# A change to a kernel

A Trainium2 kernel in raw Bass. Each change is traced through the code before it is run; then its result is given, and at the end why.

## The inputs

From the reference program:

~~~python
kernel_name = 'mk_prb_d1_jaxref_r8_bd2c1e'
~~~

The reference program's inputs, by name, type and shape:

~~~text
L0_attn_resid_stream: float32 [8, 256, 128]
L0_attn_attn_mask: int32 [2, 256]
L0_attn_W_q: float32 [16, 128, 64]
L0_attn_W_k: float32 [16, 128, 64]
L0_attn_W_v: float32 [16, 128, 64]
L0_attn_W_o: float32 [16, 64, 128]
L0_attn_b_q: float32 [16, 64]
L0_attn_b_k: float32 [16, 64]
L0_attn_b_v: float32 [16, 64]
L0_attn_b_o: float32 [128]
L0_attn_ln_w: float32 [128]
L0_attn_ln_b: float32 [128]
L0_ffn_W1: float32 [512, 128]
L0_ffn_b1: float32 [512]
L0_ffn_W2: float32 [128, 512]
L0_ffn_b2: float32 [128]
~~~

## The kernel

This version passes the check below. Parts that the changes do not touch are left out, as marked.

~~~python
import numpy as np
import concourse.bass as bass
from concourse import mybir
from contextlib import ExitStack
F32 = mybir.dt.float32
F32R = mybir.dt.float32r
ACT = mybir.ActivationFunctionType
ALU = mybir.AluOpType
AX = mybir.AxisListType
P = 128
B, S, D = 8, 256, 128
H, E = 16, 64
FF = 512
EPS = 1e-5
PAIRS = H // 2
TILES = S // P
NT = B * TILES
# ... lines 18 to 37 stand in the diff
    out = []
    for b in range(-1, B + 1):
        n = 0
        for i in range(PAIRS):
            for kind, index, off in UNITS[i]:
                if 0 <= b + off < B:
                    out.append((b, i, kind, index, b + off, n % 2))
                n += 1
    return out
ALL = all_units()
WHERE = {(u[2], u[3], u[4]): n for n, u in enumerate(ALL)}
# ... lines 49 to 53 left out
def same_bank_before(n):
    return next((m for m in range(n - 1, -1, -1) if ALL[m][5] == ALL[n][5]), None)
COPIES_PER_BATCH = {w: sum(COPIER[k] == w for u in UNITS for k, _, _ in u) for w in ("act", "dve")}
def attention_ffn_kernel(nc, resid, attn_mask, w_q, w_k, w_v, w_o, b_q, b_k, b_v, b_o, ln_w, ln_b,
                         w1, b1, w2, b2, out):
    ctx = ExitStack()
    with ctx:
        def sb(name, shape, dt=F32):
            return ctx.enter_context(nc.sbuf_tensor(name, shape, dt))
        def sem(name):
            return ctx.enter_context(nc.semaphore(name))
        ident = sb("ident", [P, P])
        ones = sb("ones", [P, P])
        tri = sb("tri", [P, 2, P])
        wq_raw = sb("wq_raw", [P, H * E])
        wk_raw = sb("wk_raw", [P, H * E])
        wv_raw = sb("wv_raw", [P, H * E])
        raw = {"q": wq_raw, "k": wk_raw, "v": wv_raw}
        whi = {n: sb(f"w{n}_hi", [P, H * E], F32R) for n in "qkv"}
        wlo = {n: sb(f"w{n}_lo", [P, H * E], F32R) for n in "qkv"}
        wo = sb("wo", [P, PAIRS, D])
        w1_raw = sb("w1_raw", [P, FC, D])
        w2_raw = sb("w2_raw", [D, FF])
        w_abs = sb("w_abs", [P, FF])
        w_below = sb("w_below", [P, FF])
        w1_tern = sb("w1_tern", [P, FC, D])
        w2_tern = sb("w2_tern", [D, FF])
        w1T = sb("w1T", [D, FC, P], F32R)
        w2T = sb("w2T", [P, FC, D])
        abs_sum = sb("abs_sum", [P, 2])
        thr = sb("thr", [P, 2])
        nthr = sb("nthr", [P, 2])
        NVEC = 2 * PAIRS + 2 + FC
        vec_rows = sb("vec_rows", [NVEC, P])
        vecs = sb("vecs", [P, NVEC])
        BQ, BK, LW, LB, B1 = 0, PAIRS, 2 * PAIRS, 2 * PAIRS + 1, 2 * PAIRS + 2
        bv_all = sb("bv_all", [P, H * E])
        bo_all = sb("bo_all", [P, D])
        b2_all = sb("b2_all", [P, D])
# ... lines 93 to 106 stand in the diff
        xnT_lo = sb("xnT_lo", [D, S], F32R)
        x2T = sb("x2T", [D, S])
        x2T_hi = sb("x2T_hi", [D, S], F32R)
        x2T_lo = sb("x2T_lo", [D, S], F32R)
        qT = sb("qT", [P, PAIRS, S])
        kT = sb("kT", [P, PAIRS, S])
        v = sb("v", [P, TILES, H * E])
        hT = sb("hT", [P, FC, S])
        zT = sb("zT", [P, PAIRS, S])
        out_sb = sb("out_sb", [P, TILES, D])
        W = S + P
        prob = sb("prob", [P, NP_BUF, 2, W])
        pT_wide = sb("pT_wide", [P, NPT_BUF, 2, S])
        pT_narrow = sb("pT_narrow", [P, NPT_BUF, 2, P])
        row_max = sb("row_max", [P, NP_BUF, 4])
        neg_max = sb("neg_max", [P, NP_BUF, 4])
        row_sum = sb("row_sum", [P, NP_BUF, 4])
        inv_sum = sb("inv_sum", [P, NP_BUF, 4])
        s_ps = ctx.enter_context(nc.psum_tensor("s_ps", [P, 2, 2, 512], F32))
        ptw_ps = ctx.enter_context(nc.psum_tensor("ptw_ps", [P, 2, S], F32))
        ptn_ps = ctx.enter_context(nc.psum_tensor("ptn_ps", [P, 512], F32))
        m_ps = [ctx.enter_context(nc.psum_tensor(f"m_ps{n}", [P, 512], F32)) for n in range(2)]
        x_in = [sem("x_in0"), sem("x_in1")]
        w_in = {n: sem(f"w{n}_in") for n in "qkv"}
        wo_in = sem("wo_in")
        w12_in = sem("w12_in")
        vec_in = sem("vec_in")
        bias_in = sem("bias_in")
        consts = sem("consts")
        pool_chain = sem("pool_chain")
        dve_chain = sem("dve_chain")
        act_chain = sem("act_chain")
# ... lines 139 to 145 stand in the diff
        abs_total = sem("abs_total")
        tern_ready = sem("tern_ready")
        w1T_ready = sem("w1T_ready")
        w2T_ready = sem("w2T_ready")
        ffn_w_ready = sem("ffn_w_ready")
        res_ready = sem("res_ready")
        norm_ready = sem("norm_ready")
        scores_ready = sem("scores_ready")
        max_ready = sem("max_ready")
        exp_done = sem("exp_done")
        inv_ready = sem("inv_ready")
        prob_ready = sem("prob_ready")
        ptw_ready = sem("ptw_ready")
        ptn_ready = sem("ptn_ready")
        ptw_copied = sem("ptw_copied")
        ptn_copied = sem("ptn_copied")
        units_ready = sem("units_ready")
        act_copied = sem("act_copied")
        dve_copied = sem("dve_copied")
# ... lines 165 to 170 stand in the diff
        out_done = sem("out_done")
        def at(b, rep, value, per_batch):
            return value if isinstance(b, int) else b * per_batch + (value - rep * per_batch)
        def wait(eng, s, b, rep, value, per_batch):
            if value > 0:
                eng.wait_ge(s, at(b, rep, value, per_batch))
        def wait_slot(eng, s, b, rep, slot):
            wait(eng, s, b, rep, PAIRS * rep + slot + 1, PAIRS)
        def wait_unit(eng, b, rep, n):
            wait(eng, units_ready, b, rep, units_done(n), PER_BATCH)
        def wait_copy(eng, b, rep, n):
            who, value = copies_done(n)
            wait(eng, copied[who], b, rep, value, COPIES_PER_BATCH[who])
        def slot_units(rep, i):
            return [(n, u) for n, u in enumerate(ALL) if u[0] == rep and u[1] == i]
        def batches(eng, body):
            for b in range(-1, REGULAR):
                body(b, b)
            with eng.Fori(REGULAR, B - 1) as b:
                body(b, REGULAR)
            body(B - 1, B - 1)
# ... lines 192 to 199 stand in the diff
            x_v = resid.rearrange("b (t p) d -> p (b t) d", p=P)
            sp.dma_start(x_all[:, 0:TILES, :], x_v[:, 0:TILES, :]).then_inc(x_in[0], 16)
# ... lines 202 to 210 stand in the diff
                    return
                wait_copy(sp, b, rep, WHERE["o", 1, rep - 1])
                sp.dma_start(out_v[b - 1], out_sb[:, :, :]).then_inc(out_done, 16)
            batches(sp, body)
            sp.wait_ge(out_done, 16 * B)
        @block.gpsimd
        def _(pool):
# ... lines 218 to 251 stand in the diff
            act.dma_start(vec_rows[BQ:BQ + PAIRS, :], b_q.rearrange("(p two) e -> p (two e)", two=2)).then_inc(vec_in, 16)
            act.dma_start(vec_rows[BK:BK + PAIRS, :], b_k.rearrange("(p two) e -> p (two e)", two=2)).then_inc(vec_in, 16)
# ... lines 254 to 278 stand in the diff
                if kind in "qk":
                    wait_unit(act, b, rep, n)
                    dst, col = (qT, BQ + index) if kind == "q" else (kT, BK + index)
                    nc.scalar.activation(dst[:, index, :], m[:, 0:S], ACT.Identity,
                                         bias=vecs[:, col:col + 1]).then_inc(act_copied, 1)
                elif kind == "f":
                    wait_unit(act, b, rep, n)
                    nc.scalar.activation(hT[:, index, :], m[:, 0:S], ACT.Relu,
                                         bias=vecs[:, B1 + index:B1 + index + 1]).then_inc(act_copied, 1)
                elif kind == "x" and index == "n":
                    wait_unit(act, b, rep, n)
                    nc.scalar.activation(xnT_hi[:, :], m[:, 0:S], ACT.Copy).then_inc(xnhi_ready, 1)
                elif kind == "x":
# ... lines 292 to 328 stand in the diff
                    act.wait_ge(w2T_ready, 1)
# ... lines 330 to 337 stand in the diff
            count = [0]
            def link(ins):
# ... lines 340 to 376 stand in the diff
                                        ALU.subtract).then_inc(w_lo_done, 1)
            def ternary(w, dst, n):
# ... lines 379 to 394 stand in the diff
                    wait(dve, xnhi_ready, b, rep, ub + 1, 1)
                    nc.vector.tensor_tensor(xnT_lo[:, :], m[:, 0:S], xnT_hi[:, :].bitcast(F32), ALU.subtract)\
                        .then_inc(dve_copied, 1)
                elif kind == "x":
                    wait(dve, x2_ready, b, rep, ub + 1, 1)
                    nc.vector.tensor_copy(x2T_hi[:, :], x2T[:, :]).then_inc(x2hi_ready, 1)
                    wait(dve, x2hi_ready, b, rep, ub + 1, 1)
                    nc.vector.tensor_tensor(x2T_lo[:, :], x2T[:, :], x2T_hi[:, :].bitcast(F32), ALU.subtract)\
                        .then_inc(dve_copied, 1)
                elif kind == "z":
                    wait_unit(dve, b, rep, n)
                    nc.vector.tensor_copy(zT[:, index, :], m[:, 0:S]).then_inc(dve_copied, 1)
                elif kind == "o":
                    wait_unit(dve, b, rep, n)
                    if index == 0:
                        wait(dve, out_done, b, rep, 16 * (rep - 1), 16)
                    row = (b - 1) * TILES + index
# ... lines 412 to 456 stand in the diff
            pe.wait_ge(consts, 3)
            pe.wait_ge(vec_in, 16 * 5)
            nc.tensor.transpose(ptn_ps[:, 0:NVEC], vec_rows[:, :], ident[0:NVEC, 0:NVEC]).then_inc(vecs_T, 1)
            def split_product(dst, lhs_hi, lhs_lo, rhs_hi, rhs_lo):
                nc.tensor.matmul(dst, lhs_lo, rhs_hi, start=True, stop=False)
                nc.tensor.matmul(dst, lhs_hi, rhs_lo, start=False, stop=False)
                return nc.tensor.matmul(dst, lhs_hi, rhs_hi, start=False, stop=True)
            def unit(n, u, b, rep):
                _, i, kind, index, ub, bank = u
                m = m_ps[bank]
                before = same_bank_before(n)
                if before is not None:
                    wait_copy(pe, b, rep, before)
# ... lines 470 to 483 stand in the diff
                    nc.tensor.matmul(m[:, 0:S], w1T[:, index, :], xnT_lo[:, :], start=True, stop=False)
                    last = nc.tensor.matmul(m[:, 0:S], w1T[:, index, :], xnT_hi[:, :], start=False, stop=True)
                elif kind == "x":
                    if index == "n":
                        wait(pe, norm_ready, b, rep, ub + 1, 1)
                    src = xn_cur if index == "n" else xh_cur
                    for t in range(TILES):
                        last = nc.tensor.transpose(m[:, t * P:t * P + P], src[:, t, :], ident[:, :])
                elif kind == "o":
                    if rep == 1 and index == 0:
                        pe.wait_ge(wo_in, 16)
                    if index == 0:
                        wait_copy(pe, b, rep, WHERE["f", FC - 1, ub])
                        wait_copy(pe, b, rep, WHERE["z", PAIRS - 1, ub])
                    toks = slice(index * P, index * P + P)
                    for c in range(FC):
                        nc.tensor.matmul(m[:, 0:D], hT[:, c, toks], w2T[:, c, :], start=(c == 0), stop=False)
                    for p in range(PAIRS):
                        last = nc.tensor.matmul(m[:, 0:D], zT[:, p, toks], wo[:, p, :], start=False, stop=(p == PAIRS - 1))
# ... lines 503 to 510 stand in the diff
                        nc.tensor.matmul(m[h * E:h * E + E, 0:S], v[:, 0, cols], pT_wide[:, j, h, :],
                                         start=True, stop=False)
                    for h in range(2):
                        cols = slice((2 * index + h) * E, (2 * index + h) * E + E)
                        last = nc.tensor.matmul(m[h * E:h * E + E, P:S], v[:, 1, cols], pT_narrow[:, j, h, :],
                                                start=False, stop=True)
                last.then_inc(units_ready, 1)
            def scores(b, rep, i):
                wait_copy(pe, b, rep, WHERE["k", i, rep])
                wait_slot(pe, exp_done, b, rep, i - 2)
                for part in range(2):
                    for h in range(2):
                        rows = slice(h * E, h * E + E)
                        bank = s_ps[:, i % 2, h, :]
                        if part == 0:
                            nc.tensor.matmul(bank[:, 0:S], qT[rows, i, P:S], kT[rows, i, :], start=True, stop=True)
                        else:
# ... lines 528 to 559 stand in the diff
                    last.then_inc(w1T_ready, 1)
                    for c in range(FC):
# ... lines 562 to 567 stand in the diff
        "L0_ffn_W1", "L0_ffn_b1", "L0_ffn_W2", "L0_ffn_b2"]
def kernel(**inputs):
    import concourse.bacc as bacc
    from concourse.bass_utils import run_bass_kernel_spmd
    nc = bacc.Bacc("TRN2", target_bir_lowering=False, num_devices=1)
# ... lines 573 to 577 left out
    args.append(nc.dram_tensor("out", (B, S, D), F32, kind="ExternalOutput").ap())
# ... lines 579 to 581 left out
~~~

## The check

Each version is built for the chip and then run in the instruction-level simulator with its race detector on. The run must end, and the outputs must be finite and agree with the reference within bounds. A version can fail by a data race, a semaphore race, a deadlock, NaN or inf, wrong values, a read of memory that it has not written, or a refusal by the build. The simulator fills memory that was never written with NaN and refuses most reads of bytes that still belong to an earlier tile.

## Change 1, to the kernel above

~~~diff
--- before.py
+++ after.py
@@ -18,20 +18,27 @@
 FC = FF // P
 SCALE = E ** -0.5
 MASKED = -3.0e38
-LAG = 2
+LAG_T = 2
+LAG_Z = 3
 NP_BUF = 4
 NPT_BUF = 2
+LN_SLOTS = (0, 1, 2, 3, 5)
 REGULAR = 2
-UNITS = [
-    [("q", 2, 0), ("k", 2, 0), ("v", (0, 1), 0), ("z", 6, -1)],
-    [("q", 3, 0), ("k", 3, 0), ("z", 7, -1)],
-    [("q", 4, 0), ("k", 4, 0), ("o", 0, -1), ("o", 1, -1), ("z", 0, 0)],
-    [("q", 5, 0), ("k", 5, 0), ("v", (1, 0), 0), ("f", 0, 0), ("z", 1, 0)],
-    [("q", 6, 0), ("k", 6, 0), ("v", (1, 1), 0), ("f", 1, 0), ("z", 2, 0)],
-    [("q", 7, 0), ("k", 7, 0), ("f", 2, 0), ("f", 3, 0), ("x", "n", 1), ("x", "h", 1), ("z", 3, 0)],
-    [("q", 0, 1), ("k", 0, 1), ("z", 4, 0)],
-    [("q", 1, 1), ("k", 1, 1), ("v", (0, 0), 1), ("z", 5, 0)],
-]
+def slot_plan(i):
+    pair = (i + 1) % PAIRS
+    late = (i - LAG_Z) % PAIRS
+    ahead = int(i + 1 >= PAIRS)
+    first = {3: [("o", 1, -1)]}.get(i, [])
+    extra = {0: [("v", (0, 0), 0)],
+             1: [("v", (0, 1), 0)],
+             2: [("o", 0, -1)],
+             4: [("v", (1, 0), 0), ("f", 0, 0)],
+             5: [("v", (1, 1), 0), ("f", 1, 0), ("f", 2, 0)],
+             6: [("f", 3, 0), ("x", "n", 1), ("x", "h", 1)]}.get(i, [])
+    return ["scores", ("q", pair, ahead), "turn_wide", ("k", pair, ahead), "turn_narrow",
+            *first, ("z", late, 0 if i >= LAG_Z else -1), *extra]
+PLAN = [slot_plan(i) for i in range(PAIRS)]
+UNITS = [[u for u in steps if not isinstance(u, str)] for steps in PLAN]
 COPIER = {"q": "act", "k": "act", "v": "dve", "f": "act", "x": "dve", "o": "dve", "z": "dve"}
 PER_BATCH = sum(len(u) for u in UNITS)
 def all_units():
@@ -93,14 +100,11 @@
         bias_out = sb("bias_out", [P, D])
         x_all = sb("x_all", [P, NT, D])
         x_res = sb("x_res", [P, NT, D])
-        xn_all = sb("xn_all", [P, NT, D])
-        stats = sb("stats", [P, NT, 6])
-        mv1 = sb("mv1", [P, NT, 2])
-        mv2 = sb("mv2", [P, NT, 2])
-        veps = sb("veps", [P, NT])
-        std = sb("std", [P, NT])
-        r1 = sb("r1", [P, NT])
-        r2 = sb("r2", [P, NT])
+        stats = sb("stats", [P, TILES, 6])
+        mv = [sb(f"mv{n}", [P, TILES, 2]) for n in range(2)]
+        veps = [sb(f"veps{n}", [P, TILES]) for n in range(2)]
+        rstd = [sb(f"rstd{n}", [P, TILES]) for n in range(2)]
+        power = sb("power", [P, TILES])
         xn_cur = sb("xn_cur", [P, TILES, D])
         xh_cur = sb("xh_cur", [P, TILES, D])
         xnT_hi = sb("xnT_hi", [D, S], F32R)
@@ -139,7 +143,10 @@
         w_hi_done = sem("w_hi_done")
         w_lo_done = sem("w_lo_done")
         var_ready = sem("var_ready")
-        std_ready = sem("std_ready")
+        rstd_ready = sem("rstd_ready")
+        stats_done = sem("stats_done")
+        mv_done = sem("mv_done")
+        xn_done = sem("xn_done")
         vecs_T = sem("vecs_T")
         vecs_ready = sem("vecs_ready")
         abs_ready = sem("abs_ready")
@@ -165,6 +172,7 @@
         copied = {"act": act_copied, "dve": dve_copied}
         xnhi_ready = sem("xnhi_ready")
         x2_ready = sem("x2_ready")
+        wv_lo_done = sem("wv_lo_done")
         x2hi_ready = sem("x2hi_ready")
         masked = sem("masked")
         maxed = sem("maxed")
@@ -192,8 +200,8 @@
             body(B, B)
         def has_scores(rep):
             return 0 <= rep < B
-        def has_tail(rep, i):
-            return 0 <= PAIRS * rep + i - LAG < PAIRS * B
+        def has_pair(rep, i):
+            return 0 <= PAIRS * rep + i < PAIRS * B
         block = ctx.enter_context(nc.Block())
         @block.sync
         def _(sp):
@@ -202,9 +210,15 @@
             for n, w in (("q", w_q), ("k", w_k)):
                 sp.dma_start(raw[n][:, :].rearrange("d (h e) -> d h e", h=H),
                              w.rearrange("h d e -> d h e")).then_inc(w_in[n], 16)
+            sp.dma_start(w1_raw[:, :, :], w1.rearrange("(c p) d -> p c d", p=P)).then_inc(w12_in, 16)
+            sp.dma_start(w2_raw[:, :], w2).then_inc(w12_in, 16)
+            sp.dma_start(wv_raw[:, :].rearrange("d (h e) -> d h e", h=H),
+                         w_v.rearrange("h d e -> d h e")).then_inc(w_in["v"], 16)
             sp.dma_start(x_all[:, TILES:NT, :], x_v[:, TILES:NT, :]).then_inc(x_in[1], 16)
+            sp.dma_start(bv_all[:, :], b_v.rearrange("(a h) e -> a (h e)", a=1).broadcast_to([P, H * E])).then_inc(bias_in, 16)
             sp.dma_start(bo_all[:, :], b_o.rearrange("(a d) -> a d", a=1).broadcast_to([P, D])).then_inc(bias_in, 16)
             sp.dma_start(b2_all[:, :], b2.rearrange("(a d) -> a d", a=1).broadcast_to([P, D])).then_inc(bias_in, 16)
+            sp.dma_start(wo[:, :, :], w_o.rearrange("(p two) e d -> (two e) p d", two=2)).then_inc(wo_in, 16)
             out_v = out.rearrange("b (t p) d -> b p t d", p=P)
             def body(b, rep):
                 if not 1 <= rep:
@@ -218,34 +232,46 @@
             nc.gpsimd.memset(ident[:, :], 0.0).then_inc(pool_chain, 1)
             nc.gpsimd.memset(tri[:, :, :], 0.0).then_inc(pool_chain, 1)
             nc.gpsimd.memset(ones[:, :], 1.0).then_inc(consts, 1)
-            pool.wait_ge(pool_chain, 2)
+            nc.gpsimd.memset(power[:, :], -0.5).then_inc(pool_chain, 1)
+            pool.wait_ge(pool_chain, 3)
             nc.gpsimd.affine_select(out=ident[:, :], in_=ident[:, :], compare_op=ALU.not_equal, fill=1.0,
                                     base=0, pattern=[[-1, P]], channel_multiplier=1).then_inc(consts, 1)
             nc.gpsimd.affine_select(out=tri[:, :, :], in_=tri[:, :, :], compare_op=ALU.is_ge, fill=MASKED,
                                     base=0, pattern=[[0, 2], [-1, P]], channel_multiplier=1).then_inc(consts, 1)
-            pool.wait_ge(bias_in, 32)
-            nc.gpsimd.tensor_tensor(bias_out[:, :], bo_all[:, :], b2_all[:, :], ALU.add).then_inc(pool_chain, 1)
-            pool.wait_ge(pool_chain, 3)
-            for s in x_in:
-                pool.wait_ge(s, 16)
-            for t in range(0, NT, TILES):
-                last = nc.gpsimd.tensor_tensor(x_res[:, t:t + TILES, :], x_all[:, t:t + TILES, :],
-                                               bias_out[:, :].unsqueeze(1).broadcast_to([P, TILES, D]), ALU.add)
-            last.then_inc(res_ready, 1)
+            def inverse_root(n, b, rep, lb):
+                wait(pool, var_ready, b, rep, 2 * lb + n + 1, 2)
+                nc.gpsimd.tensor_tensor(rstd[n][:, :], veps[n][:, :], power[:, :], ALU.pow).then_inc(rstd_ready, 1)
             def body(b, rep):
+                if rep == -1:
+                    inverse_root(0, b, rep, 0)
+                    inverse_root(1, b, rep, 0)
+                    pool.wait_ge(w_hi_done, 3)
+                    nc.gpsimd.tensor_tensor(wlo["v"][:, :], raw["v"][:, :], whi["v"][:, :].bitcast(F32),
+                                            ALU.subtract).then_inc(wv_lo_done, 1)
                 for i in range(PAIRS):
-                    if not 0 <= PAIRS * rep + i - 1 < PAIRS * B:
-                        continue
-                    wait_slot(pool, inv_ready, b, rep, i - 1)
-                    j = (i - 1) % NP_BUF
-                    nc.gpsimd.tensor_tensor(prob[:, j, 0, S:W], prob[:, j, 0, S:W],
-                                            inv_sum[:, j, 2:3].broadcast_to([P, P]), ALU.mult)
-                    nc.gpsimd.tensor_scalar(prob[:, j, 1, S:W], prob[:, j, 1, S:W], inv_sum[:, j, 3:4], 0.0,
-                                            ALU.mult, ALU.add)
-                    for h in range(2):
-                        last = nc.gpsimd.tensor_scalar(prob[:, j, h, 0:S], prob[:, j, h, 0:S],
-                                                       inv_sum[:, j, h:h + 1], 0.0, ALU.mult, ALU.add)
-                    last.then_inc(prob_ready, 1)
+                    if has_pair(rep, i - 1):
+                        wait_slot(pool, inv_ready, b, rep, i - 1)
+                        j = (i - 1) % NP_BUF
+                        nc.gpsimd.tensor_tensor(prob[:, j, 0, S:W], prob[:, j, 0, S:W],
+                                                inv_sum[:, j, 2:3].broadcast_to([P, P]), ALU.mult)
+                        nc.gpsimd.tensor_scalar(prob[:, j, 1, S:W], prob[:, j, 1, S:W], inv_sum[:, j, 3:4], 0.0,
+                                                ALU.mult, ALU.add)
+                        for h in range(2):
+                            last = nc.gpsimd.tensor_scalar(prob[:, j, h, 0:S], prob[:, j, h, 0:S],
+                                                           inv_sum[:, j, h:h + 1], 0.0, ALU.mult, ALU.add)
+                        last.then_inc(prob_ready, 1)
+                    if 0 <= rep < B - 1 and i in (LN_SLOTS[1], LN_SLOTS[3]):
+                        inverse_root(LN_SLOTS.index(i) // 2, b, rep, rep + 1)
+                    if rep == 0 and i == 1:
+                        pool.wait_ge(bias_in, 48)
+                        nc.gpsimd.tensor_tensor(bias_out[:, :], bo_all[:, :], b2_all[:, :], ALU.add)\
+                            .then_inc(pool_chain, 1)
+                        pool.wait_ge(pool_chain, 4)
+                        for t in range(0, NT, TILES):
+                            last = nc.gpsimd.tensor_tensor(x_res[:, t:t + TILES, :], x_all[:, t:t + TILES, :],
+                                                           bias_out[:, :].unsqueeze(1).broadcast_to([P, TILES, D]),
+                                                           ALU.add)
+                        last.then_inc(res_ready, 1)
             batches(pool, body)
         @block.scalar
         def _(act):
@@ -254,25 +280,13 @@
             act.dma_start(vec_rows[LW:LW + 1, :], ln_w.rearrange("(a d) -> a d", a=1)).then_inc(vec_in, 16)
             act.dma_start(vec_rows[LB:LB + 1, :], ln_b.rearrange("(a d) -> a d", a=1)).then_inc(vec_in, 16)
             act.dma_start(vec_rows[B1:B1 + FC, :], b1.rearrange("(c p) -> c p", p=P)).then_inc(vec_in, 16)
-            act.dma_start(wv_raw[:, :].rearrange("d (h e) -> d h e", h=H),
-                          w_v.rearrange("h d e -> d h e")).then_inc(w_in["v"], 16)
-            act.dma_start(bv_all[:, :], b_v.rearrange("(a h) e -> a (h e)", a=1).broadcast_to([P, H * E])).then_inc(w_in["v"], 16)
-            act.dma_start(w1_raw[:, :, :], w1.rearrange("(c p) d -> p c d", p=P)).then_inc(w12_in, 16)
-            act.dma_start(w2_raw[:, :], w2).then_inc(w12_in, 16)
-            act.dma_start(wo[:, :, :], w_o.rearrange("(p two) e d -> (two e) p d", two=2)).then_inc(wo_in, 16)
-            def square_root(n, lo, hi):
-                act.wait_ge(var_ready, n)
-                nc.scalar.activation(std[:, lo:hi], veps[:, lo:hi], ACT.Sqrt).then_inc(std_ready, 1)
             def high_part(name):
-                act.wait_ge(w_in[name], 32 if name == "v" else 16)
+                act.wait_ge(w_in[name], 16)
                 nc.scalar.activation(whi[name][:, :], raw[name][:, :], ACT.Copy).then_inc(w_hi_done, 1)
-            square_root(1, 0, TILES)
             high_part("q")
-            square_root(2, 0, TILES)
             act.wait_ge(vecs_T, 1)
             nc.scalar.activation(vecs[:, :], ptn_ps[:, 0:NVEC], ACT.Copy).then_inc(vecs_ready, 1)
             act.wait_ge(vecs_ready, 1)
-            high_part("k")
             def copy_unit(n, u, b, rep):
                 _, _, kind, index, _, bank = u
                 m = m_ps[bank]
@@ -292,37 +306,33 @@
                     wait_unit(act, b, rep, n)
                     nc.scalar.activation(x2T[:, :], m[:, 0:S], ACT.Identity, bias=vecs[:, LB:LB + 1],
                                          scale=vecs[:, LW:LW + 1]).then_inc(x2_ready, 1)
-            def body(b, rep):
-                for i in range(PAIRS):
-                    if has_tail(rep, i):
-                        j = (i - LAG) % NPT_BUF
-                        prev = PAIRS * rep + i - LAG - NPT_BUF
-                        if prev >= 0:
-                            wait_unit(act, b, rep, WHERE["z", prev % PAIRS, prev // PAIRS])
-                        wait_slot(act, ptw_ready, b, rep, i - LAG)
-                        nc.scalar.activation(pT_wide[:, j, :, :], ptw_ps[:, :, :], ACT.Copy).then_inc(ptw_copied, 1)
-                    if rep == -1 and i == 6:
-                        high_part("v")
-                        act.wait_ge(w12_in, 32)
-                        nc.scalar.activation(w_abs[:, :], w1_raw[:, :, :].rearrange("p c d -> p (c d)"), ACT.Abs,
-                                             accum_out=abs_sum[:, 0:1]).then_inc(act_chain, 1)
-                        act.wait_ge(act_chain, 1)
-                        nc.scalar.activation(w_abs[:, :], w2_raw[:, :], ACT.Abs, accum_out=abs_sum[:, 1:2])\
-                            .then_inc(abs_ready, 1)
-                    for n, u in slot_units(rep, i):
-                        copy_unit(n, u, b, rep)
-                    if has_scores(rep):
-                        wait_slot(act, max_ready, b, rep, i)
-                        j = i % NP_BUF
-                        for h in range(2):
-                            nc.scalar.activation(prob[:, j, h, 0:S], s_ps[:, i % 2, h, 0:S], ACT.Exp,
-                                                 bias=neg_max[:, j, h:h + 1], scale=SCALE,
-                                                 accum_out=row_sum[:, j, h:h + 1])
-                            last = nc.scalar.activation(prob[:, j, h, S:W], s_ps[:, i % 2, h, S:W], ACT.Exp,
-                                                        bias=neg_max[:, j, 2 + h:3 + h], scale=SCALE,
-                                                        accum_out=row_sum[:, j, 2 + h:3 + h])
-                        last.then_inc(exp_done, 1)
-                if rep == -1:
+            def exponentials(b, rep, i, h):
+                j = i % NP_BUF
+                if h == 0:
+                    wait_slot(act, max_ready, b, rep, i)
+                nc.scalar.activation(prob[:, j, h, 0:S], s_ps[:, i % 2, h, 0:S], ACT.Exp, bias=neg_max[:, j, h:h + 1],
+                                     scale=SCALE, accum_out=row_sum[:, j, h:h + 1])
+                last = nc.scalar.activation(prob[:, j, h, S:W], s_ps[:, i % 2, h, S:W], ACT.Exp,
+                                            bias=neg_max[:, j, 2 + h:3 + h], scale=SCALE,
+                                            accum_out=row_sum[:, j, 2 + h:3 + h])
+                if h == 1:
+                    last.then_inc(exp_done, 1)
+            def copy_wide(b, rep, i):
+                prev = i - LAG_T - NPT_BUF
+                if has_pair(rep, prev):
+                    wait_unit(act, b, rep, WHERE["z", prev % PAIRS, rep + prev // PAIRS])
+                wait_slot(act, ptw_ready, b, rep, i - LAG_T)
+                nc.scalar.activation(pT_wide[:, (i - LAG_T) % NPT_BUF, :, :], ptw_ps[:, :, :], ACT.Copy)\
+                    .then_inc(ptw_copied, 1)
+            def prepare_ffn(step):
+                if step == 0:
+                    act.wait_ge(w12_in, 32)
+                    nc.scalar.activation(w_abs[:, :], w1_raw[:, :, :].rearrange("p c d -> p (c d)"), ACT.Abs,
+                                         accum_out=abs_sum[:, 0:1]).then_inc(act_chain, 1)
+                    act.wait_ge(act_chain, 1)
+                    nc.scalar.activation(w_abs[:, :], w2_raw[:, :], ACT.Abs, accum_out=abs_sum[:, 1:2])\
+                        .then_inc(abs_ready, 1)
+                else:
                     act.wait_ge(w1T_ready, 1)
                     nc.scalar.activation(w1T[:, :, :].rearrange("d c p -> d (c p)"), ptn_ps[:, :], ACT.Copy)\
                         .then_inc(ffn_w_ready, 1)
@@ -330,8 +340,25 @@
                     nc.scalar.activation(w2T[:, :, :].rearrange("p c d -> p (c d)"),
                                          ptw_ps[:, :, :].rearrange("p a b -> p (a b)"), ACT.Copy)\
                         .then_inc(ffn_w_ready, 1)
-                    square_root(3, TILES, NT)
-                    square_root(4, TILES, NT)
+            def body(b, rep):
+                for i in range(PAIRS):
+                    units = slot_units(rep, i)
+                    if rep == -1 and i == PAIRS - 1:
+                        high_part("k")
+                    if has_pair(rep, i - 1):
+                        exponentials(b, rep, i - 1, 0)
+                    for n, u in units[:1]:
+                        copy_unit(n, u, b, rep)
+                    if has_pair(rep, i - 1):
+                        exponentials(b, rep, i - 1, 1)
+                    if has_pair(rep, i - LAG_T):
+                        copy_wide(b, rep, i)
+                    for n, u in units[1:]:
+                        copy_unit(n, u, b, rep)
+                    if rep == 0 and i < 2:
+                        prepare_ffn(i)
+                if rep == -1:
+                    high_part("v")
             batches(act, body)
         @block.vector
         def _(dve):
@@ -340,37 +367,44 @@
                 count[0] += 1
                 ins.then_inc(dve_chain, 1)
                 dve.wait_ge(dve_chain, count[0])
-            def variances(src, mv, lo, hi):
-                for t in range(lo, hi):
-                    last = nc.vector.bn_stats(stats[:, t, :], src[:, t, :])
-                link(last)
-                for t in range(lo, hi):
-                    last = nc.vector.bn_aggr(mv[:, t, :], stats[:, t, :])
-                link(last)
-                nc.vector.tensor_scalar(veps[:, lo:hi], mv[:, lo:hi, 1], EPS, None, ALU.add).then_inc(var_ready, 1)
-            def layernorms(group, lo, hi):
-                dve.wait_ge(x_in[group], 16)
-                variances(x_all, mv1, lo, hi)
-                dve.wait_ge(std_ready, 2 * group + 1)
-                link(nc.vector.reciprocal(r1[:, lo:hi], std[:, lo:hi]))
-                for t in range(lo, hi):
-                    last = nc.vector.tensor_scalar(xn_all[:, t, :], x_all[:, t, :], mv1[:, t, 0:1], r1[:, t:t + 1],
+            def tiles_of(b, t):
+                n = b * TILES + t
+                return slice(n, n + 1) if isinstance(b, int) else bass.ds(n, 1)
+            def ln_statistics(n, b, rep, lb):
+                for t in range(TILES):
+                    src = x_all[:, tiles_of(b + (lb - rep), t), :] if n == 0 else xn_cur[:, t:t + 1, :]
+                    last = nc.vector.bn_stats(stats[:, t, :], src.rearrange("p a d -> p (a d)"))
+                last.then_inc(stats_done, 1)
+            def ln_variance(n, b, rep, lb):
+                if rep == -1:
+                    dve.wait_ge(stats_done, n + 1)
+                for t in range(TILES):
+                    last = nc.vector.bn_aggr(mv[n][:, t, :], stats[:, t, :])
+                last.then_inc(mv_done, 1)
+                wait(dve, mv_done, b, rep, 2 * lb + n + 1, 2)
+                nc.vector.tensor_scalar(veps[n][:, :], mv[n][:, :, 1], EPS, None, ALU.add).then_inc(var_ready, 1)
+            def ln_apply(n, b, rep, lb):
+                wait(dve, rstd_ready, b, rep, 2 * lb + n + 1, 2)
+                dst = (xn_cur, xh_cur)[n]
+                for t in range(TILES):
+                    src = x_all[:, tiles_of(b + (lb - rep), t), :] if n == 0 else xn_cur[:, t:t + 1, :]
+                    last = nc.vector.tensor_scalar(dst[:, t:t + 1, :], src, mv[n][:, t, 0:1], rstd[n][:, t:t + 1],
                                                    ALU.subtract, ALU.mult)
-                link(last)
-                variances(xn_all, mv2, lo, hi)
-                dve.wait_ge(std_ready, 2 * group + 2)
-                link(nc.vector.reciprocal(r2[:, lo:hi], std[:, lo:hi]))
-            def normalise(b):
-                for t in range(TILES):
-                    n = b * TILES + t
-                    if isinstance(b, int):
-                        tile, one = slice(n, n + 1), slice(n, n + 1)
-                    else:
-                        tile, one = bass.ds(n, 1), bass.ds(n, 1)
-                    nc.vector.tensor_copy(xn_cur[:, t:t + 1, :], xn_all[:, tile, :])
-                    last = nc.vector.tensor_scalar(xh_cur[:, t:t + 1, :], xn_all[:, tile, :], mv2[:, one, 0],
-                                                   r2[:, one], ALU.subtract, ALU.mult)
-                last.then_inc(norm_ready, 1)
+                last.then_inc(xn_done if n == 0 else norm_ready, 1)
+                if n == 0:
+                    wait(dve, xn_done, b, rep, lb + 1, 1)
+            def ln_stage(stage, b, rep, lb):
+                if stage == 0:
+                    ln_statistics(0, b, rep, lb)
+                elif stage == 1:
+                    ln_variance(0, b, rep, lb)
+                elif stage == 2:
+                    ln_apply(0, b, rep, lb)
+                    ln_statistics(1, b, rep, lb)
+                elif stage == 3:
+                    ln_variance(1, b, rep, lb)
+                else:
+                    ln_apply(1, b, rep, lb)
             def low_part(name, n):
                 dve.wait_ge(w_hi_done, n)
                 nc.vector.tensor_tensor(wlo[name][:, :], raw[name][:, :], whi[name][:, :].bitcast(F32),
@@ -379,16 +413,15 @@
                 link(nc.vector.tensor_scalar(w_below[:, :], w, nthr[:, n:n + 1], None, ALU.is_lt))
                 return nc.vector.scalar_tensor_tensor(out=dst, in0=w, scalar=thr[:, n:n + 1], in1=w_below[:, :],
                                                       op0=ALU.is_gt, op1=ALU.subtract)
-            layernorms(0, 0, TILES)
-            normalise(0)
+            dve.wait_ge(x_in[0], 16)
+            for stage in range(len(LN_SLOTS)):
+                ln_stage(stage, -1, -1, 0)
             def copy_unit(n, u, b, rep):
                 _, _, kind, index, ub, bank = u
                 m = m_ps[bank]
                 if kind == "v":
                     half, t = index
                     wait_unit(dve, b, rep, n)
-                    if rep == -1:
-                        dve.wait_ge(w_in["v"], 32)
                     cols = slice(half * 512, half * 512 + 512)
                     nc.vector.tensor_tensor(v[:, t, cols], m[:, :], bv_all[:, cols], ALU.add).then_inc(dve_copied, 1)
                 elif kind == "x" and index == "n":
@@ -412,45 +445,56 @@
                     tile = slice(row, row + 1) if isinstance(b, int) else bass.ds(row, 1)
                     nc.vector.tensor_tensor(out_sb[:, index:index + 1, :], m[:, 0:D].unsqueeze(1), x_res[:, tile, :],
                                             ALU.add).then_inc(dve_copied, 1)
+            def inverse_sums(b, rep, i):
+                wait_slot(dve, exp_done, b, rep, i)
+                j = i % NP_BUF
+                nc.vector.reciprocal(inv_sum[:, j, :], row_sum[:, j, :]).then_inc(inv_ready, 1)
+            def row_maxima(b, rep, i):
+                wait_slot(dve, scores_ready, b, rep, i)
+                sc = s_ps[:, i % 2, :, :]
+                j = i % NP_BUF
+                diag = sc[:, :, P:W]
+                mask = tri[:, :, :].rearrange("p a k -> p (a k)").unsqueeze(1).broadcast_to([P, 2, 2 * P])
+                nc.vector.tensor_tensor(diag, diag, mask, ALU.add).then_inc(masked, 1)
+                wait_slot(dve, masked, b, rep, i)
+                nc.vector.reduce_max(row_max[:, j, 0:2], sc[:, :, 0:S], AX.X)
+                nc.vector.reduce_max(row_max[:, j, 2:4], sc[:, :, S:W], AX.X).then_inc(maxed, 1)
+                wait_slot(dve, maxed, b, rep, i)
+                nc.vector.tensor_scalar(neg_max[:, j, :], row_max[:, j, :], -SCALE, None, ALU.mult)\
+                    .then_inc(max_ready, 1)
+            def copy_narrow(b, rep, i):
+                wait_slot(dve, ptn_ready, b, rep, i - LAG_T)
+                nc.vector.tensor_copy(pT_narrow[:, (i - LAG_T) % NPT_BUF, :, :],
+                                      ptn_ps[:, 0:S].rearrange("p (h q) -> p h q", h=2)).then_inc(ptn_copied, 1)
+            def ternary_weights():
+                dve.wait_ge(abs_total, 1)
+                link(nc.vector.tensor_scalar(thr[:, :], ptn_ps[:, 64:66], 0.5 / (FF * D), 0.5 * EPS, ALU.mult, ALU.add))
+                link(nc.vector.tensor_scalar(nthr[:, :], thr[:, :], -1.0, None, ALU.mult))
+                link(ternary(w1_raw[:, :, :].rearrange("p c d -> p (c d)"),
+                             w1_tern[:, :, :].rearrange("p c d -> p (c d)"), 0))
+                ternary(w2_raw[:, :], w2_tern[:, :], 1).then_inc(tern_ready, 1)
             def body(b, rep):
                 for i in range(PAIRS):
-                    if 0 <= PAIRS * rep + i - 1 < PAIRS * B:
-                        wait_slot(dve, exp_done, b, rep, i - 1)
-                        j = (i - 1) % NP_BUF
-                        nc.vector.reciprocal(inv_sum[:, j, :], row_sum[:, j, :]).then_inc(inv_ready, 1)
+                    if rep == -1 and i == PAIRS - 1:
+                        low_part("q", 1)
+                        low_part("k", 2)
+                    if has_pair(rep, i - 1):
+                        inverse_sums(b, rep, i - 1)
                     if has_scores(rep):
-                        wait_slot(dve, scores_ready, b, rep, i)
-                        sc = s_ps[:, i % 2, :, :]
-                        j = i % NP_BUF
-                        diag = sc[:, :, P:W]
-                        mask = tri[:, :, :].rearrange("p a k -> p (a k)").unsqueeze(1).broadcast_to([P, 2, 2 * P])
-                        nc.vector.tensor_tensor(diag, diag, mask, ALU.add).then_inc(masked, 1)
-                        wait_slot(dve, masked, b, rep, i)
-                        nc.vector.reduce_max(row_max[:, j, 0:2], sc[:, :, 0:S], AX.X)
-                        nc.vector.reduce_max(row_max[:, j, 2:4], sc[:, :, S:W], AX.X).then_inc(maxed, 1)
-                        wait_slot(dve, maxed, b, rep, i)
-                        nc.vector.tensor_scalar(neg_max[:, j, :], row_max[:, j, :], -SCALE, None, ALU.mult)\
-                            .then_inc(max_ready, 1)
-                    if has_tail(rep, i):
-                        wait_slot(dve, ptn_ready, b, rep, i - LAG)
-                        nc.vector.tensor_copy(pT_narrow[:, (i - LAG) % NPT_BUF, :, :],
-                                              ptn_ps[:, 0:S].rearrange("p (h q) -> p h q", h=2)).then_inc(ptn_copied, 1)
-                    if rep == -1 and i == 6:
-                        for n, name in enumerate("qkv"):
-                            low_part(name, n + 1)
+                        row_maxima(b, rep, i)
+                    if has_pair(rep, i - LAG_T):
+                        copy_narrow(b, rep, i)
+                    if rep == 0 and i == 0:
+                        dve.wait_ge(x_in[1], 16)
+                        dve.wait_ge(bias_in, 48)
+                    if rep == 1 and i == 0:
+                        dve.wait_ge(res_ready, 1)
                     for n, u in slot_units(rep, i):
                         copy_unit(n, u, b, rep)
-                    if i == 3 and 0 <= rep < B - 1:
-                        normalise(b + 1)
-                if rep == -1:
-                    dve.wait_ge(abs_total, 1)
-                    link(nc.vector.tensor_scalar(thr[:, :], ptn_ps[:, 64:66], 0.5 / (FF * D), 0.5 * EPS, ALU.mult, ALU.add))
-                    link(nc.vector.tensor_scalar(nthr[:, :], thr[:, :], -1.0, None, ALU.mult))
-                    link(ternary(w1_raw[:, :, :].rearrange("p c d -> p (c d)"),
-                                 w1_tern[:, :, :].rearrange("p c d -> p (c d)"), 0))
-                    ternary(w2_raw[:, :], w2_tern[:, :], 1).then_inc(tern_ready, 1)
-                    layernorms(1, TILES, NT)
-                    dve.wait_ge(res_ready, 1)
+                    if 0 <= rep < B - 1 and i in LN_SLOTS:
+                        ln_stage(LN_SLOTS.index(i), b, rep, rep + 1)
+                    if rep == 0 and i == 1:
+                        ternary_weights()
             batches(dve, body)
         @block.tensor
         def _(pe):
@@ -470,14 +514,14 @@
                 if kind in "qk":
                     if rep == -1:
                         pe.wait_ge(w_lo_done, 1 if kind == "q" else 2)
-                    if index in (0, 1):
+                    if index == 0:
                         wait_copy(pe, b, rep, WHERE["x", "h", ub])
                     cols = slice(index * P, index * P + P)
                     last = split_product(m[:, 0:S], whi[kind][:, cols], wlo[kind][:, cols], x2T_hi[:, :], x2T_lo[:, :])
                 elif kind == "v":
                     half, t = index
-                    if rep == -1:
-                        pe.wait_ge(w_lo_done, 3)
+                    if rep == 0:
+                        pe.wait_ge(wv_lo_done, 1)
                     cols, toks = slice(half * 512, half * 512 + 512), slice(t * P, t * P + P)
                     last = split_product(m[:, :], x2T_hi[:, toks], x2T_lo[:, toks], whi["v"][:, cols], wlo["v"][:, cols])
                 elif kind == "f":
@@ -503,8 +547,8 @@
                 else:
                     if index in (0, PAIRS // 2):
                         wait_copy(pe, b, rep, WHERE["v", (index // (PAIRS // 2), 1), ub])
-                    wait_slot(pe, ptw_copied, b, rep, i - LAG)
-                    wait_slot(pe, ptn_copied, b, rep, i - LAG)
+                    wait_slot(pe, ptw_copied, b, rep, i - LAG_Z)
+                    wait_slot(pe, ptn_copied, b, rep, i - LAG_Z)
                     j = index % NPT_BUF
                     for h in range(2):
                         cols = slice((2 * index + h) * E, (2 * index + h) * E + E)
@@ -528,32 +572,29 @@
                             last = nc.tensor.matmul(bank[:, S:W], qT[rows, i, 0:P], kT[rows, i, 0:P],
                                                     start=True, stop=True)
                 last.then_inc(scores_ready, 1)
-            def transposes(b, rep, i):
-                if rep == 0 and i == LAG:
+            def turn_wide(b, rep, i):
+                if rep == 0 and i == LAG_T:
                     pe.wait_ge(ffn_w_ready, 2)
-                wait_slot(pe, prob_ready, b, rep, i - LAG)
-                wait_slot(pe, ptw_copied, b, rep, i - LAG - 1)
-                wait_slot(pe, ptn_copied, b, rep, i - LAG - 1)
-                j = (i - LAG) % NP_BUF
+                wait_slot(pe, prob_ready, b, rep, i - LAG_T)
+                wait_slot(pe, ptw_copied, b, rep, i - LAG_T - 1)
+                j = (i - LAG_T) % NP_BUF
                 for h in range(2):
                     nc.tensor.transpose(ptw_ps[:, h, 0:P], prob[:, j, h, S:W], ident[:, :])
                     last = nc.tensor.transpose(ptw_ps[:, h, P:S], prob[:, j, h, 0:P], ident[:, :])
                 last.then_inc(ptw_ready, 1)
+            def turn_narrow(b, rep, i):
+                wait_slot(pe, ptn_copied, b, rep, i - LAG_T - 1)
+                j = (i - LAG_T) % NP_BUF
                 for h in range(2):
                     last = nc.tensor.transpose(ptn_ps[:, h * P:h * P + P], prob[:, j, h, P:S], ident[:, :])
                 last.then_inc(ptn_ready, 1)
-            def body(b, rep):
-                for i in range(PAIRS):
-                    if has_scores(rep):
-                        scores(b, rep, i)
-                    if has_tail(rep, i):
-                        transposes(b, rep, i)
-                    for n, u in slot_units(rep, i):
-                        unit(n, u, b, rep)
-                if rep == -1:
+            def prepare_ffn(step):
+                if step == 0:
                     pe.wait_ge(abs_ready, 1)
                     pe.wait_ge(vecs_ready, 1)
-                    nc.tensor.matmul(ptn_ps[:, 64:66], ones[:, :], abs_sum[:, :], start=True, stop=True).then_inc(abs_total, 1)
+                    nc.tensor.matmul(ptn_ps[:, 64:66], ones[:, :], abs_sum[:, :], start=True, stop=True)\
+                        .then_inc(abs_total, 1)
+                else:
                     pe.wait_ge(tern_ready, 1)
                     for c in range(FC):
                         last = nc.tensor.transpose(ptn_ps[:, c * P:c * P + P], w1_tern[:, c, :], ident[:, :])
@@ -562,6 +603,23 @@
                         last = nc.tensor.transpose(ptw_ps[:, c // 2, (c % 2) * P:(c % 2) * P + P],
                                                    w2_tern[:, c * P:c * P + P], ident[:, :])
                     last.then_inc(w2T_ready, 1)
+            def body(b, rep):
+                for i in range(PAIRS):
+                    units = iter(slot_units(rep, i))
+                    for step in PLAN[i]:
+                        if step == "scores":
+                            if has_scores(rep):
+                                scores(b, rep, i)
+                        elif step == "turn_wide":
+                            if has_pair(rep, i - LAG_T):
+                                turn_wide(b, rep, i)
+                        elif step == "turn_narrow":
+                            if has_pair(rep, i - LAG_T):
+                                turn_narrow(b, rep, i)
+                        elif 0 <= rep + step[2] < B:
+                            unit(*next(units), b, rep)
+                    if rep == 0 and i < 2:
+                        prepare_ffn(i)
             batches(pe, body)
 _INS = ["L0_attn_resid_stream", "L0_attn_attn_mask", "L0_attn_W_q", "L0_attn_W_k", "L0_attn_W_v", "L0_attn_W_o",
         "L0_attn_b_q", "L0_attn_b_k", "L0_attn_b_v", "L0_attn_b_o", "L0_attn_ln_w", "L0_attn_ln_b",
~~~

### Trace

1. Hunks in order.
- Constants: `LAG` splits into `LAG_T = 2` and `LAG_Z = 3`; `LN_SLOTS` is added; `UNITS` now comes from `slot_plan`.
- Buffers: `xn_all`, `std`, `r1`, `r2` go; two-tile `stats`, `mv`, `veps`, `rstd`, `power` come.
- Semaphores: `rstd_ready`, `stats_done`, `mv_done`, `xn_done`, `wv_lo_done` are added.
- SP: takes over the w1, w2, wv, bv, wo loads; `bias_in` totals 48.
- Pool: `power`, `inverse_root` with `ALU.pow`, wv low part, `x_res` moved to rep 0 slot 1, without its `x_in` waits.
- ACT: exponentials run one slot late, split by head; `copy_wide`; `prepare_ffn`.
- DVE: layernorm in five stages per batch; ternary weights in rep 0.
- PE: `turn_wide` and `turn_narrow` are separated, and the body walks `PLAN`.

2. Units. Each slot has q, k, z (24), plus v 4, o 2, f 4, x 2, which gives 36, even, so banks keep alternating over batches. Rep -1 holds only xn, xh (slot 6) and q0, k0 (slot 7). Rep 0 lacks z5, z6, z7, o0, o1. Rep 8 holds just those five. PE takes `next(units)` under `0 <= rep + step[2] < B`, the filter of `all_units`, so the order agrees in every rep. `m_ps` reuse is held by `wait_copy(pe, b, rep, before)`.

3. Do moved units overwrite live operands? v half 0 (pairs 0-3) is rewritten in slots 0 and 1; its last reader z3 is in slot 6. Half 1 is rewritten in slots 4 and 5; z7 is in slot 2. z0 waits for v (0,1) from slot 1, z4 for (1,1) from slot 5. In slot 3, o1 precedes z0, so `zT[:,0]` is rewritten only after both o units. `hT` is rewritten from slot 4, after o1. In slot 6 the order is q7, k7, z3, f3, xn, xh, so `xnT` and `x2T` are replaced after their last readers. Each copier waits on its unit, and the Trainium skill's TensorE page says matmuls complete in program order. None is overwritten early.

4. Attention buffers. At slot i, `copy_wide` writes `pT_wide[(i-2)%2]`; the old pair i-4 is read by z in slot i-1, and the `prev` wait names that z. Rep 2, i=2: prev = -2, so z6 of rep 1, in slot 1 of rep 2. DVE's narrow copy waits on `ptn_ready` from PE's slot i, behind z of slot i-1. z waits for both copied counts of pair i-3. `prob` pair i-1 reuses pair i-5, turned in PE slot i-3, before scores(i-1), which lead to `max_ready`. `inv_sum` has the same distance. `s_ps` is refilled after `exp_done` of pair i-2. Last trip, rep 8: exponentials at i=0 use (-1)%4=3 and (-1)%2=1, the places of pair 7; turns run at i=0 and 1; z7 at i=2 waits for pair 63's copies, made in slot 1.

5. Deadlock between split steps? PE `turn_wide(i)` needs Pool's pair i-2 from slot i-1, which needs DVE's `inv_ready`, which needs ACT's second exponential in slot i-1. That one sits after ACT's q copy, whose q unit PE issued in slot i-1 before its turn. ACT then copies wide before k, and PE turns wide before k. Pool in slot 1 waits for `var_ready` from the end of DVE slot 1; DVE there needs PE slot 1, whose turn uses Pool's slot 0. In slot 3 the same holds with Pool's slot 2. No cycle.

6. Layernorm counts. Batch lb gives `var_ready` 2lb+1 and 2lb+2; Pool waits for the same values, and DVE waits for the same on `rstd_ready`. Batch 0: 1, 2. In rep 0: 3 (slot 1), 4 (slot 3). At rep 2, `at` gives 2b+3 and 2b+4, batch b+1; the last loop trip b=6 prepares batch 7. `LN_SLOTS.index(1)//2` is 0 and `index(3)//2` is 1.

7. After rep -1, `ln_variance` no longer waits on `stats_done`. The Trainium skill's VectorE page warns that adjacent read-after-write is stale without a semaphore. Is it adjacent? Statistics end slot 0 and aggregation ends slot 1; between them `wait_slot(dve, masked, ...)` waits on a later instruction of the same strict FIFO. Slots 2 and 3 repeat this. Within slot 2, `xn_done` separates the `xn_cur` write from its statistics; `mv_done` separates aggregation from `veps`. Reusing `stats` for n=1 comes after `mv_done`. The gap is bridged.

8. `xn_cur` is rewritten in slot 2, `xh_cur` in slot 5. PE read both in slot 6 of the previous rep, and DVE's x copies there waited through ACT's `xnhi_ready` and `x2_ready`, which follow the units. PE's next read waits for `norm_ready` = ub+1. Pool rewrites `rstd[n]` after a later `var_ready`, behind DVE's apply. Ordered.

9. Removed load waits. `x_res` reads all of `x_all` with no `x_in` wait. Pool first runs `inverse_root(0, ..., 1)`, waiting for `var_ready` 3; DVE raises that in slot 1, after `dve.wait_ge(x_in[1], 16)` in slot 0 and `x_in[0]` at the start. So both loads have landed. `bv_all` is behind `bias_in` 48, the full three DMAs. `wlo["v"]`: Pool waits `w_hi_done` 3, ACT waited for `w_in["v"]`, and PE waits `wv_lo_done` at rep 0. DVE waits `res_ready` before the first o in rep 1. `pool_chain` reaches 3 before the selects and 4 after `bias_out`.

10. FFN preparation. ACT takes |w1|, |w2| after rep 0 slot 0, PE writes `ptn_ps[:,64:66]` after `vecs_ready`, DVE reads it at slot 1's end, and PE overwrites it after `tern_ready`. ACT's copies give `ffn_w_ready` 2, awaited before the first turn at i=2, covering both ptw and ptn. The first f is in slot 4. `link` counts 1 to 4 in one place. No stage waits on a later slot.

11. Operands. Removing `xn_all` (8 KiB per partition) outweighs the additions. Pool touches only SBUF. `rstd = veps ** -0.5` has shapes [128,2], and `power` is written before the `pool_chain` 3 wait. The Trainium skill does not say whether `pow` works there, nor does it limit the squeezed runtime slice given to `bn_stats`. That leaves small uncertainty without a printed fault.

12. No fault is traced. The riskiest new access is Pool's read of `x_all` in rep 0, closed by `var_ready` 3 behind DVE's `x_in[1]` wait; next is the unwaited `stats` read, closed by the `masked` wait. The forecast is a pass, with residual doubt over `pow` on Pool and the left-out counting helpers.

Verdict before the run: it passes the check (chance of passing: 84 in 100).

### Result

The version passed the check.

## Why change 1 passed

A near version failed with a data race:

~~~text
RaceCondition: Single-core race (core 0)
READ(power) without proper synchronization with prior op WRITE(power) which is Pool instruction #8, but this READ is only synchronized with Pool instructions through #6.
Prior Instruction I-94 :  PL Memset out=[dt.float32@power_set:[[2, 128], [1, 2]]] mode=Const constant=3204448256 
Current Instruction I-103 :  PL TensorTensor wait:S[var_ready]>=1 out=[dt.float32@rstd0_set:[[2, 128], [1, 2]]] in=[dt.float32@veps0_set:[[2, 128], [1, 2]], dt.float32@power_set:[[2, 128], [1, 2]]] op=AluOpType.pow  update:S[rstd_ready]++1
~~~

From that version to this one:

~~~diff
--- before.py
+++ after.py
@@ -233,6 +233,6 @@
             nc.gpsimd.memset(tri[:, :, :], 0.0).then_inc(pool_chain, 1)
             nc.gpsimd.memset(ones[:, :], 1.0).then_inc(consts, 1)
-            nc.gpsimd.memset(power[:, :], -0.5)
-            pool.wait_ge(pool_chain, 2)
+            nc.gpsimd.memset(power[:, :], -0.5).then_inc(pool_chain, 1)
+            pool.wait_ge(pool_chain, 3)
             nc.gpsimd.affine_select(out=ident[:, :], in_=ident[:, :], compare_op=ALU.not_equal, fill=1.0,
                                     base=0, pattern=[[-1, P]], channel_multiplier=1).then_inc(consts, 1)
@@ -267,5 +267,5 @@
                         nc.gpsimd.tensor_tensor(bias_out[:, :], bo_all[:, :], b2_all[:, :], ALU.add)\
                             .then_inc(pool_chain, 1)
-                        pool.wait_ge(pool_chain, 3)
+                        pool.wait_ge(pool_chain, 4)
                         for t in range(0, NT, TILES):
                             last = nc.gpsimd.tensor_tensor(x_res[:, t:t + TILES, :], x_all[:, t:t + TILES, :],
~~~

The new operand `power` is written and read on the same engine. Pool fills it with `nc.gpsimd.memset(power[:, :], -0.5)`, and `inverse_root` reads it in the `ALU.pow` instruction.

The near version had the bare memset and `pool.wait_ge(pool_chain, 2)`. Its only two increments came from the `ident` and `tri` memsets. The message names the pair: I-94 writes `power` as Pool instruction #8, and I-103 reads it while synchronized only through #6, likely the `tri` memset. I-103's `var_ready` wait adds nothing, because DVE's statistics do not depend on that memset.

Here the memset carries `.then_inc(pool_chain, 1)` and Pool waits for 3. Three increments exist at that point, so 3 requires all of them, and every later Pool instruction follows that wait. The later count moves too: `bias_out` makes the fourth increment, and `x_res` waits for 4. A wait left at 3 would already be met before `bias_out` was written (not run).

The deciding rule comes from the message: Pool program order alone does not order this read after the write. The GPSIMD page warns of stale bytes where a different core wrote the partitions. Here both operands are the same 128-partition tensor, so each core rereads its own share. Harm on a chip is not shown by either run.

The trace in hindsight. The forecast was right. Step 9 recounts `pool_chain` correctly, to 3 before the selects and 4 after `bias_out`, and step 11 states that `power` is written before the wait for 3. Together they close the place the near version broke, though step 12 ranks the `x_all` and `stats` reads above it.

One count in step 10 is false: `link` counts 1 to 5, not 1 to 4. It is called for `thr`, for `nthr`, around the first `ternary`, and once inside each of the two `ternary` calls. Each call waits for its own count, so the verdict is unaffected.

The result settles for the build and simulator that `ALU.pow` on Pool and the squeezed `bn_stats` source are accepted and give values within bounds. The waits through `units_done` and `copies_done` rested on left-out lines; the run found no race or deadlock there. Nothing here is settled for the chip.

To carry over. When a change adds a constant filled by a Pool memset and read by a later Pool instruction, check that the memset or a later Pool compute instruction ahead of the read increments a semaphore that Pool awaits before the read, directly or through another engine that waited for it and then signals Pool, or that an explicit drain stands between, and recount every later wait on that same semaphore.
